# A change to a kernel

A Trainium2 kernel in Tile. Each change is traced through the code before it is run; then its result is given, and at the end why.

## The inputs

From the reference program:

~~~python
kernel_name = 'mk_gnn_resnorm_d1_gnn_r8_db2771'
_drawn_inputs = setup_inputs
def setup_inputs(seed: int=0):
    np.random.seed(seed)
    _w = jnp.asarray
    def _rec_inputs():
        import jax
        import jax.numpy as jnp
        _gk = jax.random.key(seed)
        x = -0.000202 + 1 * jax.random.normal(jax.random.fold_in(_gk, 1), (6250, 128), jnp.float32)
        _s = jax.random.randint(jax.random.fold_in(_gk, 2), (100000,), 0, 6250, jnp.int32)
        _d = jax.random.randint(jax.random.fold_in(_gk, 3), (100000,), 0, 6250, jnp.int32)
        _loop = jnp.arange(6250, dtype=jnp.int32)
        src = jnp.concatenate([_s, _d, _loop])
        dst = jnp.concatenate([_d, _s, _loop])
        _o = jnp.argsort(dst, stable=True)
        src = src[_o]
        dst = dst[_o]
        edge_attr_128 = -6.47781e-05 + 0.999943 * jax.random.normal(jax.random.fold_in(_gk, 11), (206250, 128), jnp.float32)
        return (x, src, dst, edge_attr_128)
    x, src, dst, edge_attr_128 = _rec_inputs()
    def _L0_gnn_setup():
        import jax, jax.numpy as jnp
        import numpy as np
        N_NODES = 6250
        N_EDGES = 200000
        DIM_H = 128
        N_HEADS = 8
        OUT_DIM = DIM_H // N_HEADS
        key = jax.random.key(seed)
        ks = jax.random.split(key, 7)
        scale = 1.0 / np.sqrt(DIM_H)
        return {'h': jax.random.normal(ks[0], (N_NODES, DIM_H), dtype=jnp.float32), 'edge_attr': jax.random.normal(ks[1], (N_EDGES, DIM_H), dtype=jnp.float32), 'WQ': jax.random.normal(ks[2], (DIM_H, DIM_H), dtype=jnp.float32) * scale, 'WK': jax.random.normal(ks[3], (DIM_H, DIM_H), dtype=jnp.float32) * scale, 'WV': jax.random.normal(ks[4], (DIM_H, DIM_H), dtype=jnp.float32) * scale, 'WE': jax.random.normal(ks[5], (DIM_H, DIM_H), dtype=jnp.float32) * scale, 'edge_index': jax.random.randint(ks[6], (2, N_EDGES), 0, N_NODES, dtype=jnp.int64)}
    _L0_gnn_all = _L0_gnn_setup()
    _L0_gnn_in = {k: v for k, v in _L0_gnn_all.items() if k in ('WQ', 'WK', 'WV', 'WE')}
    del _L0_gnn_all
    return {'x': x, 'src': src, 'dst': dst, 'edge_attr_128': edge_attr_128, 'L0_gnn_WQ': _L0_gnn_in['WQ'], 'L0_gnn_WK': _L0_gnn_in['WK'], 'L0_gnn_WV': _L0_gnn_in['WV'], 'L0_gnn_WE': _L0_gnn_in['WE']}
def setup_inputs(seed=0):
    import zlib
    import numpy as np
    out = dict(_drawn_inputs(seed))
    spreads = {}
    factors = {}
    for name, (base, spread) in spreads.items():
        noise = np.random.default_rng([zlib.crc32(name.encode()), seed]).standard_normal(out[name].shape)
        drawn = base * np.exp(spread * noise) if base else spread * noise
        out[name] = jnp.asarray(drawn.astype(out[name].dtype))
    for name, factor in factors.items():
        out[name] = (out[name] * factor).astype(out[name].dtype)
    return out
~~~

## The kernel

This version passes the check below.

~~~python
from contextlib import ExitStack
import concourse.bass as bass
import concourse.tile as tile
from concourse import mybir
from concourse.bass import ds
from concourse._compat import with_exitstack
F32 = mybir.dt.float32
I32 = mybir.dt.int32
BF16 = mybir.dt.bfloat16
U8 = mybir.dt.uint8
AF = mybir.ActivationFunctionType
ALU = mybir.AluOpType
AX = mybir.AxisListType
P = 128
N, E, D, H, DH = 6250, 206250, 128, 8, 16
NT = (E + P - 1) // P
EPAD = NT * P
B = 4
G = 4
HW = 64
HALF = 16
DRIFT = 24
LEFT, RIGHT = 1, 1
XC = LEFT + N + RIGHT
MW = D + H
CH = 8
GB = 13
XB = 12
LOCK = XB + 6
STEP = 3
GLEAD = 2
OHB = 3
TAIL = 8
NX = 7
LAST = NT - TAIL
QL = N // P
HEAD = 132
NG = (NT + G - 1) // G
AHEAD = 2
EB = 6
SLAG = 2
WT = 8
RC = 16
NJ = (NT + WT - 1) // WT
QW = 42
QP = 3
QROWS = QP * QW
QLOOK = 3
QREG = 16
COL0 = 26
COLP = (2,1)
COLN = 16
COLV = 64
COLL = 8
RING = 4096
MR = 3 * WT + 2
QR = 5
SUMS = 8
XT_AT = RING + P
NB = (N + P - 1) // P
def cut_batches():
    out, t = [], 0
    while t < NT:
        k = B
        if t >= NT - TAIL:
            k = 2 if NT - t > 3 else 1
        out.append(range(t, t + k))
        t += k
    return out
def column_tiles():
    batches = cut_batches()
    at = (COL0 + k * COLP[0] // COLP[1] for k in range(len(batches)))
    return [batches[b][-1] for b in at if b < len(batches) and batches[b][-1] < NT - TAIL - 4 * B]
def col_runs(v):
    n = len(column_tiles()) * (P - COLV, COLV)[v]
    return -(-n // (COLN * P))
def column_runs(srcT, v):
    import numpy as np
    cols = srcT.reshape(NT, P)[column_tiles()]
    cols = (cols[:, :P - COLV], cols[:, P - COLV:])[v].ravel()
    runs = np.zeros((col_runs(v) * P, COLN), cols.dtype)
    runs.ravel()[:len(cols)] = cols
    return np.ascontiguousarray(runs.reshape(col_runs(v), P, COLN).transpose(1, 0, 2).reshape(P, -1))
def pair_of(t):
    return (t // (2 * G), t // G % 2) if t < LAST else (NT, 1)
def pair_start(k):
    return (2 * k * G * N + NT // 2) // NT - DRIFT
def window_start(t):
    k, half = pair_of(t)
    return QL * P + HW if k == NT else pair_start(k) + HALF * half
def q_built(j):
    return min(NB, (j * N // NJ + 3 * P - 1) // P)
@with_exitstack
def edge_attention(ctx: ExitStack, tc: tile.TileContext, x, xT, srcT, srcA, srcV, dstT, dstB, dst0, bnd, loB, onB, onQ, eaT,
                   wq, wkv, we, out, kv, qtab, qs, relD, relO):
    nc = tc.nc
    cp = ctx.enter_context(tc.tile_pool(name="const", bufs=1))
    xz = cp.tile([P, XC, 2], F32, name="xz")
    xT_sb = xz[:, :, 0]
    C0 = min(NT, HEAD)
    src_sb = [cp.tile([P, C0], I32, name="src0"), cp.tile([P, max(1, NT - C0)], I32, name="src1")]
    nc.sync.dma_start(src_sb[0], srcT[:, :C0])
    wkv_sb = cp.tile([D, 2 * D], F32, name="wkv_sb")
    nc.scalar.dma_start(wkv_sb, wkv)
    wq_sb = cp.tile([D, D], F32, name="wq_sb")
    we_sb = cp.tile([D, D], F32, name="we_sb")
    nc.scalar.dma_start(we_sb, we)
    nc.scalar.dma_start(wq_sb, wq)
    steps5 = cp.tile([MR, WT * HW], BF16, name="steps5")
    steps_q = cp.tile([QR, QROWS], BF16, name="steps_q")
    nc.sync.dma_start(steps_q, onQ)
    nc.sync.dma_start(steps5, onB)
    ones = cp.tile([P, 1], F32, name="ones")
    nc.vector.memset(ones, 1.0)
    iota_f = cp.tile([P, P], F32, name="iota_f")
    shift = cp.tile([P, 3 * P], F32, name="shift")
    ident = cp.tile([P, P], F32, name="ident")
    onehots = [cp.tile([P, 2, B, P], F32, name=f"onehot{i}") for i in range(OHB)]
    cnt_i = cp.tile([1, 1], I32, name="cnt_i")
    batches = cut_batches()
    nbat = len(batches)
    col_batches = [t // B for t in column_tiles()]
    col_at = [cp.tile([P, col_runs(v), COLN], I32, name=f"col_at{v}") for v in range(2)]
    def src_col(t):
        return src_sb[0][:, t:t + 1] if t < C0 else src_sb[1][:, t - C0:t - C0 + 1]
    with ExitStack() as fast:
        ip = fast.enter_context(tc.tile_pool(name="init", bufs=1))
        ep = fast.enter_context(tc.tile_pool(name="edges", bufs=EB))
        cuts = [XC * i // NX for i in range(NX + 1)]
        for i, (a, b) in enumerate(zip(cuts, cuts[1:])):
            st = ep.tile([P, CH * P], F32, name="ea")
            nc.sync.dma_start(st[:, :b - a], xT[:, a:b])
            if i % 2:
                nc.vector.tensor_copy(xT_sb[:, a:b], st[:, :b - a])
            else:
                nc.scalar.copy(xT_sb[:, a:b], st[:, :b - a])
        lo_sb = ip.tile([P, 2, 2], I32, name="lo_sb")
        nc.scalar.dma_start(lo_sb, loB.rearrange("(g p) h -> p g h", p=P))
        io_i = ip.tile([P, 3 * P], I32, name="io_i")
        nc.gpsimd.iota(io_i, pattern=[[1, 3 * P]], base=-P, channel_multiplier=-1)
        io2 = ip.tile([P, P], I32, name="io2")
        nc.gpsimd.iota(io2, pattern=[[1, P]], base=0, channel_multiplier=0)
        nc.vector.tensor_scalar(shift[:HW], io_i[:HW], 0, None, op0=ALU.is_equal)
        nc.vector.tensor_scalar(shift[HW:], io_i[HW:], HALF - HW, None, op0=ALU.is_equal)
        nc.vector.tensor_scalar(ident, io_i[:, P:2 * P], 0, None, op0=ALU.is_equal)
        for h in range(2):
            for tl in onehots:
                nc.vector.memset(tl[:, h, :, HW - HW * h:P - HW * h], 0.0)
        nc.vector.tensor_copy(iota_f, io2)
        dB_sb = [ip.tile([P, WT * P], I32, name="dB_sb", bufs=1)]
        nc.scalar.dma_start(dB_sb[0][:min(P, NJ)], dstB[:min(P, NJ)])
        bnd_c = ip.tile([P, (NJ + P - 1) // P], I32, name="bnd_c")
        nc.scalar.dma_start(bnd_c, bnd[1:].rearrange("o (g p) -> p (o g)", p=P))
        starts = ip.tile([1, NJ], I32, name="starts")
        nc.scalar.dma_start(starts, dst0)
        bnd_r = ip.tile([1, NJ], I32, name="bnd_r")
        nc.scalar.dma_start(bnd_r, bnd[:1, :NJ])
        nc.vector.tensor_tensor(starts, starts, bnd_r, op=ALU.min)
        nc.vector.tensor_scalar(starts, starts, QP, None, op0=ALU.mult)
        third = ip.tile([P, 1], I32, name="third")
        nc.gpsimd.iota(third, pattern=[[0, 1]], base=0, channel_multiplier=21846)
        nc.vector.tensor_scalar(third, third, 16, None, op0=ALU.arith_shift_right)
        node = ip.tile([P, 1], F32, name="node")
        nc.vector.tensor_copy(node, third)
        cn = ip.tile([P, 16], F32, name="cn")
        nc.vector.memset(cn, 0.0)
        counts = []
        def count(rows, cl, vals, hi):
            nc.vector.tensor_scalar(cl, vals, 0.0, float(hi), op0=ALU.max, op1=ALU.min)
            nc.vector.tensor_tensor(cl, cl, vals, op=ALU.is_equal)
            nc.vector.tensor_reduce(cn[:rows, len(counts):len(counts) + 1], cl, axis=AX.X, op=ALU.add)
            counts.append(rows)
        counted = []
        def from_window(i):
            a, k = i * P, min(P, NJ - i * P)
            if i == len(dB_sb):
                dB_sb.append(ip.tile([P, WT * P], I32, name="dB_sb", bufs=1))
                nc.sync.dma_start(dB_sb[i][:k], dstB[a:a + k])
            d = dB_sb[i]
            w = ip.tile([P, 1], F32, name="wq0", bufs=2)
            nc.vector.tensor_tensor(w[:k], d[:k, :1], bnd_c[:k, i:i + 1], op=ALU.min)
            r = ip.tile([P, WT * P], BF16, name="relq", bufs=1)
            nc.vector.tensor_scalar(r[:k], d[:k], w[:k], None, op0=ALU.subtract)
            nc.sync.dma_start(relD[a:a + k, 0], r[:k])
            cl = ep.tile([P, CH * P], F32, name="ea")
            nc.vector.tensor_tensor(cl[:k], r[:k], r[:k], op=ALU.mult)
            r2 = ip.tile([P, WT * P], BF16, name="relq2", bufs=1)
            nc.scalar.copy(r2[:k], cl[:k])
            nc.sync.dma_start(relD[a:a + k, 1], r2[:k])
            v = ip.tile([P, WT * P], BF16, name="relv", bufs=1)
            nc.vector.tensor_tensor(v[:k], cl[:k], r2[:k], op=ALU.subtract)
            nc.sync.dma_start(relD[a:a + k, 2], v[:k])
            cl = ep.tile([P, CH * P], F32, name="ea")
            u = ip.tile([P, 2, WT * P], BF16, name="relo", bufs=1)
            nc.vector.tensor_tensor(u[:k, 0].rearrange("p (h e) -> p h e", h=2),
                                    d[:k].rearrange("p (h e) -> p h e", h=2),
                                    lo_sb[:k, i, :, None].to_broadcast([k, 2, WT * P // 2]), op=ALU.subtract)
            nc.sync.dma_start(relO[a:a + k, 0], u[:k, 0])
            nc.vector.tensor_tensor(cl[:k], u[:k, 0], u[:k, 0], op=ALU.mult)
            v = ip.tile([P, WT * P], BF16, name="relv", bufs=1)
            nc.scalar.copy(u[:k, 1], cl[:k])
            nc.sync.dma_start(relO[a:a + k, 1], u[:k, 1])
            nc.vector.tensor_tensor(v[:k], cl[:k], u[:k, 1], op=ALU.subtract)
            nc.sync.dma_start(relO[a:a + k, 2], v[:k])
            counted.append((k, u, r))
        def count_window():
            k, u, r = counted.pop(0)
            cl = ep.tile([P, CH * P], F32, name="ea")
            count(k, cl[:k], r[:k], QW - 1)
            count(k, cl[:k], u[:k, 0], HW - 1)
        def late_loads():
            if NT > C0:
                nc.sync.dma_start(src_sb[1], srcT[:, C0:])
        def count_inside():
            nc.vector.tensor_reduce(cn[:, :1], cn, axis=AX.X, op=ALU.add)
            pc = psT.tile([1, 1], F32, name="pc", tag="oT")
            nc.tensor.matmul(pc, cn[:, :1], ones, start=True, stop=True)
            nc.vector.tensor_copy(cnt_i, pc)
        gp = fast.enter_context(tc.tile_pool(name="gather", bufs=GB))
        wp = fast.enter_context(tc.tile_pool(name="work", bufs=3))
        sp = fast.enter_context(tc.tile_pool(name="sums", bufs=7))
        psE = fast.enter_context(tc.tile_pool(name="psE", bufs=1, space=bass.MemoryType.PSUM))
        psQ = fast.enter_context(tc.tile_pool(name="psQ", bufs=1, space=bass.MemoryType.PSUM))
        psT = fast.enter_context(tc.tile_pool(name="psT", bufs=2, space=bass.MemoryType.PSUM))
        psA = fast.enter_context(tc.tile_pool(name="psA", bufs=2, space=bass.MemoryType.PSUM))
        psX = fast.enter_context(tc.tile_pool(name="psX", bufs=1, space=bass.MemoryType.PSUM))
        psM = fast.enter_context(tc.tile_pool(name="psM", bufs=1, space=bass.MemoryType.PSUM))
        rows5 = [cp.tile([MR, P], BF16, name=f"rows5{i}") for i in range(3)]
        for tl in rows5:
            nc.vector.memset(tl, 1.0)
        exp_p = psX.tile([P, 2, B, H], F32, name="exp_p")
        def pair_bank(i, name, shape):
            pool, tag = ((psE, "eps"), (psT, "oT"), (psQ, "qps"), (psT, "oT"))[i % 4]
            return pool.tile(shape, F32, name=name, tag=tag)
        KB = 4
        def table(b0):
            st = ep.tile([P, CH * P], F32, name="ea").rearrange("p (k f) -> p k f", k=KB)
            blocks = range(b0, min(NB, b0 + KB))
            for b in blocks:
                n = min(P, N - b * P)
                ps = pair_bank(b, "kvacc", [P, 2 * D])
                made = nc.tensor.matmul(ps[:n], xT_sb[:, LEFT + b * P:LEFT + b * P + n], wkv_sb,
                                        start=True, stop=True)
                if b % 2:
                    nc.vector.tensor_copy(st[:n, b - b0, :], ps[:n])
                else:
                    nc.scalar.copy(st[:n, b - b0, :], ps[:n])
            full = [b for b in blocks if (b + 1) * P <= N]
            if full:
                nc.sync.dma_start(
                    kv[b0 * P:(b0 + len(full)) * P].rearrange("(b p) f -> p b f", p=P),
                    st[:, :len(full), :])
            if len(full) < len(blocks):
                b = blocks[-1]
                nc.sync.dma_start(kv[b * P:N], st[:N - b * P, b - b0, :])
            return made
        manual = []
        xbs, stores, norms, pending, ready, finished, loaded_x = {}, [], [], [], [], [], set()
        built, qwork, loaded, regs, rels = [], [], {}, [], {}
        def q_rows(q):
            n = min(P, N - q * P)
            ps = psT.tile([P, D], F32, name="qrows", tag="oT")
            nc.tensor.matmul(ps[:n], xT_sb[:, LEFT + q * P:LEFT + q * P + n], wq_sb, start=True, stop=True)
            yield ps
            st = wp.tile([P, QP, D], BF16, name="qst", bufs=2)
            r1 = wp.tile([P, D], F32, name="qr1", bufs=2)
            yield nc.vector.tensor_copy(st[:n, 0, :], ps[:n])
            yield nc.vector.tensor_tensor(r1[:n], ps[:n], st[:n, 0, :], op=ALU.subtract)
            yield nc.vector.tensor_copy(st[:n, 1, :], r1[:n])
            yield nc.vector.tensor_tensor(st[:n, 2, :], r1[:n], st[:n, 1, :], op=ALU.subtract)
            nc.sync.dma_start(qs[q * P * QP:(q * P + n) * QP].rearrange("(p s) f -> p s f", s=QP), st[:n])
            built.append(q)
        def build_q(until, now):
            while qwork or (now and len(built) < until):
                if not qwork:
                    qwork.append(q_rows(len(built)))
                if next(qwork[0], None) is None:
                    qwork.pop()
                if not now:
                    break
        def load_q(j):
            if j >= NJ or j in loaded:
                return
            if j % QREG == 0:
                regs[:] = nc.values_load_multi_w_load_instructions(
                    starts[0:1, j:min(NJ, j + QREG)], engines=(mybir.EngineType.SP,),
                    min_val=0, max_val=(N - QW) * QP,
                    skip_runtime_bounds_check_because="starts are bounded by bnd")[1]
            loaded[j] = wp.tile([QROWS, D], BF16, name="qw", bufs=QLOOK + 2)
            nc.sync.dma_start(loaded[j], qs[ds(regs[j % QREG], QROWS), :])
        rows_q = [cp.tile([QR, WT * P], BF16, name=f"rows_q{i}") for i in range(3)]
        for tl in rows_q:
            nc.vector.memset(tl, 1.0)
        def load_rel(c):
            if c < NJ and c not in rels:
                rels[c] = rows_q[c % 3]
                nc.sync.dma_start(rels[c][:3], relD[c])
        chunks, aggs, sums, st8, expanded = {}, {}, {}, {}, {}
        ohs, ohTs = {}, {}
        def load_chunk(c):
            if c in chunks or c * CH >= NT:
                return
            n = min(CH, NT - c * CH) * P
            tl = ep.tile([P, CH * P], F32, name="ea")
            nc.sync.dma_start(tl[:, :n], eaT[:, c * CH * P:c * CH * P + n])
            chunks[c] = tl
        def ea_tiles(t, n):
            load_chunk(t // CH)
            j = t % CH * P
            return chunks[t // CH][:, j:j + n * P]
        def lag(b):
            return max(STEP, 12 - (b - LOCK) // 16)
        col_tiles, xz_bytes = {}, xz.rearrange("p n z -> p (n z)").bitcast(U8)
        used = [0]
        copied, projected = [0, 0], []
        share = [P - COLV, COLV]
        ahead, read, at_hand = [[], []], [0, 0], [None, None]
        def addresses(v):
            while len(ahead[v]) < 2 and read[v] < len(col_batches) * share[v]:
                r = read[v] // COLN
                read[v] += COLN
                ahead[v].append(nc.values_load_multi_w_load_instructions(
                    col_at[v][r % P:r % P + 1, r // P],
                    engines=((mybir.EngineType.Activation, mybir.EngineType.DVE)[v],),
                    min_val=XT_AT + 8 * LEFT - 4, max_val=XT_AT + 8 * (LEFT + N - 1),
                    skip_runtime_bounds_check_because="edges name nodes")[1])
        def column(at, n, dt):
            at = at.with_bounds(min_val=XT_AT + 8 * LEFT - 4, max_val=XT_AT + 8 * (LEFT + N - 1),
                                guaranteed_mod_val=0, out_of_modulus=4)
            return xz_bytes[:, ds(at - XT_AT, n)].bitcast(dt)
        def due(b, v, part):
            n = int((b + part - 1 - COL0 + COLL) * COLP[1] * share[v] / COLP[0] + 1e-6) // (1 + v) * (1 + v)
            return min(n, len(col_batches) * share[v])
        def copy(v):
            c, (k, i) = copied[v] % COLN, divmod(copied[v], share[v])
            if c == 0:
                addresses(v)
                at_hand[v] = ahead[v].pop(0)
            copied[v] += 1 + v
            if k not in col_tiles:
                col_tiles[k] = wp.tile([P, P], F32, name="xcol", bufs=6)
            to, at = col_tiles[k], at_hand[v]
            if v:
                i += share[0]
                nc.vector.tensor_tensor(to.bitcast(I32)[:, i:i + 2], column(at[c], 8, I32),
                                        column(at[c + 1], 8, I32), op=ALU.bitwise_or)
            else:
                nc.scalar.copy(to[:, i:i + 1], column(at[c], 4, F32))
        def columns(b, part=1.0):
            while copied[0] < due(b, 0, part):
                copy(0)
        def run(b, part):
            if due(b, 1, part) - copied[1] >= COLN // 2:
                for i in range(COLN // 2):
                    if i == COLN // 4:
                        yield
                    if copied[1] < len(col_batches) * share[1]:
                        copy(1)
        def project_columns(b):
            if b not in col_batches:
                return
            g = gathered[b]
            k = col_batches.index(b)
            pk = psT.tile([P, 2 * D], F32, name="colkv", tag="oT")
            nc.tensor.matmul(pk, col_tiles.pop(k), wkv_sb, start=True, stop=True)
            projected.append((g, pk))
        def place_columns():
            while projected:
                g, pk = projected.pop()
                nc.scalar.copy(g[:, B - 1, :], pk)
        def gather(b, made=None):
            rows, f = (x, D) if b < XB else (kv, 2 * D)
            g = gp.tile([P, B, 2 * D], F32, name="kvrows")
            for i, t in enumerate(batches[b]):
                if b in col_batches and i == B - 1:
                    continue
                k = min(P, (E - t * P + 63) // 64 * 64)
                if k < P:
                    nc.vector.memset(g[k:, i, :], 0.0)
                ins = nc.gpsimd.indirect_dma_start(
                    out=g[:k, i, :f], out_offset=None, in_=rows,
                    in_offset=bass.IndirectOffsetOnAxis(ap=src_col(t)[:k], axis=0))
                if i == 0 and b >= LOCK:
                    made = expanded[b - lag(b)]
                if i == 0 and made is not None:
                    tc.add_manual_dep(ins.ins, made.ins.name,
                                      mybir.DependencyInfo(mybir.DependencyClass.Sync, mybir.DependencyReason.DATA),
                                      reason="gathers keep to TensorE's pace")
            return g
        def project(g, n):
            pt = psT.tile([P, B, P], F32, name="xtps", tag="oT")
            for i in range(n):
                nc.tensor.transpose(pt[:, i, :], g[:, i, :D], ident)
            xgT = wp.tile([P, B, P], F32, name="xgT", tag="kq", bufs=2)
            nc.scalar.copy(xgT[:, :n], pt[:, :n])
            for i in range(0, n, 2):
                k = min(2, n - i)
                pk = pair_bank(i // 2, "kvps", [P, 2, 2 * D])
                for j in range(k):
                    nc.tensor.matmul(pk[:, j, :], xgT[:, i + j, :], wkv_sb, start=True, stop=True)
                nc.scalar.copy(g[:, i:i + k, :], pk[:, :k, :])
        def pairs(b):
            return 2 if b % 2 == 0 and b + 1 < nbat and batches[b + 1][-1] < LAST else 1
        def load_rows(c):
            if c < NJ and c not in rows_in:
                rows_in.add(c)
                nc.sync.dma_start(rows5[c % 3][:3 * WT], relO[c].rearrange("r (t e) -> (r t) e", t=WT))
        marks, rows_in = {}, set()
        def stage_0(b):
            if b in ohs:
                return
            t0, n, k = batches[b][0], len(batches[b]), pairs(b)
            m = psT.tile([P, 2 * B, HW], F32, name="marks", tag="oT")
            n_ = n if k == 1 else 2 * B
            i0 = t0 % WT
            nc.tensor.matmul(m[:, :n_].rearrange("p t w -> p (t w)"), rows5[t0 // WT % 3],
                             steps5[:, i0 * HW:(i0 + n_) * HW], start=True, stop=True)
            oh = onehots[used[0] % OHB]
            used[0] += 1
            h = pair_of(t0)[1]
            for i in range(k):
                ohs[b + i] = oh[:, h + i]
            marks[b] = m, oh, h, n, k
        def mark(b):
            if b not in marks:
                return
            m, oh, h, n, k = marks.pop(b)
            base = oh[:, h, :n, HW * h:HW * h + HW]
            if k == 2:
                (p_, *dims) = [list(x) for x in base.ap]
                base = bass.AP(tensor=base.tensor, offset=base.offset, ap=[p_, [B * P + HW, 2], *dims])
                m = m.rearrange("p (k b) w -> p k b w", k=2)
            else:
                m = m[:, :n]
            nc.scalar.activation(base, m, AF.Relu)
        marks_t = {}
        def stage_0t(b):
            if b in marks_t or b in ohTs:
                return
            t0, n = batches[b][0], len(batches[b])
            m = psM.tile([QROWS, B * P], F32, name="marks_t")
            for i in range(0, n * P, WT * P - t0 % WT * P):
                e0 = (t0 * P + i) % (WT * P)
                w = min(n * P - i, WT * P - e0)
                nc.tensor.matmul(m[:, i:i + w], steps_q, rels[(t0 * P + i) // (WT * P)][:, e0:e0 + w], start=True, stop=True)
            marks_t[b] = m, n
        def mark_t(b):
            if b not in marks_t:
                return
            m, n = marks_t.pop(b)
            ohTs[b] = wp.tile([QROWS, B * P], BF16, name="onehotT", bufs=4)
            nc.scalar.activation(ohTs[b][:, :n * P], m[:, :n * P], AF.Relu)
        def stage_a(b, g):
            t0, n = batches[b][0], len(batches[b])
            if b < XB:
                project(g, n)
            ohT = ohTs.pop(b)
            pq = psQ.tile([P, B, D], F32, name="qps")
            for i in range(n):
                expanded[b] = nc.tensor.matmul(pq[:, i, :], ohT[:, i * P:i * P + P], loaded[t0 // WT],
                                               start=True, stop=True)
            pe = psE.tile([P, B, D], F32, name="eps")
            ea = ea_tiles(t0, n)
            for i in range(n):
                nc.tensor.matmul(pe[:, i, :], ea[:, i * P:i * P + P], we_sb, start=True, stop=True)
            st8[b] = [n, g, pq, pe]
        def products(b):
            n, g, pq, pe = st8[b]
            t0 = wp.tile([P, B, D], F32, name="kq", bufs=2)
            nc.vector.tensor_tensor(t0[:, :n], g[:, :n, :D], pq[:, :n], op=ALU.mult)
            yield
            nc.vector.tensor_tensor(t0[:, :n], t0[:, :n], pe[:, :n], op=ALU.mult)
            st8[b] = [n, g, t0]
        def group(b):
            a = b - b % 2
            return [a, a + 1] if pairs(a) == 2 else [b]
        scored, weighed = {}, {}
        def scores(b):
            n, g, t0 = st8[b]
            a = group(b)[0]
            if a == b:
                scored[a] = wp.tile([P, 2, B, H], F32, name="sc", bufs=2)
            nc.vector.tensor_reduce(scored[a][:, b - a, :n], t0[:, :n].rearrange("p b (h d) -> p b h d", h=H),
                                    axis=AX.X, op=ALU.add)
            st8[b] = [n, g]
            yield
            if group(b)[-1] == b:
                sc = scored[a] if a < b else scored[a][:, 0, :n]
                nc.vector.tensor_scalar(sc, sc, -20.0, 20.0, op0=ALU.max, op1=ALU.min)
        def weigh(b):
            a = group(b)[0]
            if group(b)[-1] != b:
                return
            n, sc = st8[b][0], scored.pop(a)
            m = wp.tile([P, 2, B, MW], F32, name="msg", bufs=2)
            if a < b:
                nc.scalar.activation(exp_p, sc, AF.Exp, scale=0.25)
                nc.scalar.activation(m[:, :, :, D:], sc, AF.Exp, scale=0.25)
            else:
                nc.scalar.activation(exp_p[:, b % 2, :n], sc[:, 0, :n], AF.Exp, scale=0.25)
                nc.scalar.activation(m[:, 0, :n, D:], sc[:, 0, :n], AF.Exp, scale=0.25)
            for u in group(b):
                weighed[u] = m[:, u - a]
        def windows(q):
            return [(k, pair_start(k) - q * P) for k in range(min(NT, LAST + 2 * G - 1) // (2 * G))
                    if -HW - HALF < pair_start(k) - q * P < P]
        def add_windows(ps, q, first, stop):
            parts = windows(q)
            for i, (k, s) in enumerate(parts):
                nc.tensor.matmul(ps, shift[:, P - s:2 * P - s], sums[k // 2][:, k % 2],
                                 start=first and i == 0, stop=stop and i == len(parts) - 1)
        fins = {}
        def finish(q):
            ps = psT.tile([P, MW], F32, name="finps", tag="oT")
            add_windows(ps, q, True, True)
            if q % 2 == 0:
                fins[q] = sp.tile([P, 2, MW], F32, name="fin", bufs=2)
            fin = fins[q - q % 2]
            nc.scalar.copy(fin[:, q % 2], ps)
            if q % 2:
                q -= 1
                pending.append(layernorm(nc, sp, fins.pop(q), xbs.pop(q), out, q, 2, stores))
        def messages(b):
            n, g = st8[b]
            nc.vector.tensor_tensor(
                weighed[b][:, :n, :D].rearrange("p b (h d) -> p b h d", h=H),
                g[:, :n, D:].rearrange("p b (h d) -> p b h d", h=H),
                exp_p[:, b % 2, :n, :, None].to_broadcast([P, n, H, DH]), op=ALU.mult)
        def stage_c(b):
            n, m, oh = st8.pop(b)[0], weighed.pop(b), ohs.pop(b)
            for i in range(n):
                t = batches[b][i]
                k, half = pair_of(t)
                q = t * N // NT // P
                if q % 2 == 0 and q < NB and q not in loaded_x:
                    loaded_x.add(q)
                    xbs[q] = load_x(nc, sp, x, q, min(2, NB - q))
                final = k == NT
                u = k if final else k // 2
                first = u not in aggs
                if first:
                    aggs[u] = psA.tile([P, 2, MW], F32, name="agg")
                    if final:
                        add_windows(aggs[u][:, 0], QL, True, False)
                tail = k == NT if t == NT - 1 else pair_of(t + 1)[0] != k
                nc.tensor.matmul(aggs[u][:, 0 if final else k % 2], oh[:, i, :], m[:, i, :],
                                 start=not final and t % (2 * G) == 0, stop=tail)
                if tail and final:
                    norms.extend(late + pending)
                    late.clear()
                    pending.clear()
                    while norms:
                        fill()
                    norms.append(layernorm(nc, sp, aggs.pop(u)[:, :1], xbs.pop(QL), out, QL, 1, stores))
                elif tail and (k % 2 == 1 or t == LAST - 1):
                    sums[u] = sp.tile([P, 2, MW], F32, name="sum", bufs=SUMS)
                    nc.scalar.copy(sums[u][:, :k % 2 + 1], aggs.pop(u)[:, :k % 2 + 1])
                    while len(finished) < QL and all(v // 2 <= u for v, _ in windows(len(finished))):
                        ready.append(len(finished))
                        finished.append(u)
        gathered = {b: gather(b) for b in range(2)}
        for b0 in range(0, NB, KB):
            made = table(b0)
            if b0 < 4 * KB:
                a = XC * b0 // (4 * KB)
                nc.vector.memset(xz[:, a:XC * (b0 + KB) // (4 * KB), 1], 0.0)
            if b0 == 2 * KB:
                load_chunk(0)
            for b in range(len(gathered), min(XB, nbat)):
                if (b - 2 if b < 5 else b) * KB > b0:
                    break
                gathered[b] = gather(b, made=made)
        assert len(gathered) == min(XB, nbat)
        from_window(0)
        build_q(q_built(QLOOK + 2), True)
        for v in range(2):
            nc.sync.dma_start(col_at[v], (srcA, srcV)[v].rearrange("p (r c) -> p r c", c=COLN))
            nc.vector.tensor_scalar(col_at[v], col_at[v], 8, XT_AT + 8 * LEFT, op0=ALU.mult, op1=ALU.add)
        odd = col_at[1].rearrange("p r (c z) -> p (r c) z", z=2)[:, :, 1]
        nc.vector.tensor_scalar(odd, odd, 4, None, op0=ALU.subtract)
        load_rel(0)
        load_rel(1)
        load_rows(0)
        load_rows(1)
        for j in range(QLOOK):
            load_q(j)
        def fill(rows=True):
            if qwork and rows:
                build_q(0, False)
            elif norms and next(norms[0], None) is None:
                norms.pop(0)
        held, late = [], []
        for b in range(nbat + 5):
            on = b < nbat
            if b >= XB and not manual:
                manual.append(fast.enter_context(tc.manual_schedule()))
            held += [(b + SLAG, store) for store in stores]
            stores.clear()
            if held and (held[0][0] <= b or b >= nbat):
                held.pop(0)[1]()
            if b < nbat:
                load_chunk(batches[b][0] // CH + EB - 3)
                if batches[b][0] % WT == 0:
                    load_rows(batches[b][0] // WT + 1)
                    load_rel(batches[b][0] // WT + 2)
                load_q(batches[b][0] // WT + QLOOK)
                g = gathered.pop(b)
                if b == min(XB, nbat - 1):
                    late_loads()
                if b == 14:
                    from_window(1)
                if b == 12:
                    count_window()
                if b == 24:
                    count_window()
                if b == 0:
                    for u in range(min(2, nbat)):
                        stage_0t(u)
                        mark_t(u)
                stage_a(b, g)
                if b + GLEAD < nbat and b + GLEAD not in gathered:
                    gathered[b + GLEAD] = gather(b + GLEAD)
            norms.extend(late)
            late[:] = pending
            pending.clear()
            if b >= nbat:
                norms.extend(late)
                late.clear()
            made = products(b - 1) if 0 <= b - 1 < nbat else iter(())
            summed = scores(b - 2) if 0 <= b - 2 < nbat else iter(())
            next(made, None)
            for _ in run(b, 0.5) if on else ():
                fill(False)
            fill(False)
            next(made, None)
            next(summed, None)
            for _ in run(b, 1.0) if on else ():
                fill()
            fill()
            fill()
            next(summed, None)
            if 0 <= b - 4 < nbat:
                messages(b - 4)
            if 0 <= b - 2 < nbat:
                weigh(b - 2)
            while qwork and b > XB:
                build_q(0, False)
            place_columns()
            if 0 <= b - 2 < nbat:
                stage_0(b - 2)
            if b + 2 < nbat:
                stage_0t(b + 2)
            if b < nbat:
                columns(b)
            mark(b - 2)
            if b + 2 < nbat:
                mark_t(b + 2)
            for _ in range(len(ready) if b >= nbat - 2 else 1):
                if ready:
                    finish(ready.pop(0))
            if b == min(60, nbat):
                count_inside()
            if 0 <= b - 4 < nbat:
                stage_c(b - 4)
            if b < nbat:
                project_columns(b + GLEAD)
                build_q(q_built(min(NJ - 1, batches[b][0] // WT + QLOOK + 2)), True)
                if not qwork and len(built) < q_built(
                        min(NJ - 1, batches[min(nbat - 1, b + 3)][0] // WT + QLOOK + 2)):
                    qwork.append(q_rows(len(built)))
                    next(qwork[0])
            if b == min(80, nbat + 1):
                inside = nc.values_load(cnt_i[0:1, 0:1], min_val=0, max_val=2 * EPAD,
                                        skip_runtime_bounds_check_because="two counts of EPAD edges")
        assert not ready and len(finished) == QL
        norms.extend(late + pending)
        while norms:
            fill()
        for store in [f for _, f in held] + stores:
            store()
    with tc.If(inside != 2 * E):
        any_order(tc, x, xT_sb, srcT, dstT, eaT, wq_sb, we_sb, iota_f, out, kv, qtab)
@with_exitstack
def any_order(ctx, tc, x, xT_sb, srcT, dstT, eaT, wq_sb, we_sb, iota_f, out, kv, qtab):
    nc = tc.nc
    ap = ctx.enter_context(tc.tile_pool(name="any", bufs=1))
    lp = ctx.enter_context(tc.tile_pool(name="anyl", bufs=2))
    ps1 = ctx.enter_context(tc.tile_pool(name="anyps", bufs=2, space=bass.MemoryType.PSUM))
    for b in range(NB):
        n = min(P, N - b * P)
        ps = ps1.tile([P, D], F32, name="qtps")
        nc.tensor.matmul(ps[:n], xT_sb[:, LEFT + b * P:LEFT + b * P + n], wq_sb, start=True, stop=True)
        st = lp.tile([P, D], F32, name="qts")
        nc.scalar.copy(st[:n], ps[:n])
        nc.sync.dma_start(qtab[b * P:b * P + n], st[:n])
    acc = ap.tile([P, NB, MW], F32, name="acc")
    nc.vector.memset(acc, 0.0)
    with tc.For_i(0, NT, 1) as t:
        ea = lp.tile([P, P], F32, name="aea")
        nc.sync.dma_start(ea, eaT[:, ds(t * P, P)])
        si = lp.tile([P, 1], I32, name="asi")
        nc.sync.dma_start(si, srcT[:, ds(t, 1)])
        di = lp.tile([P, 1], I32, name="adi")
        nc.sync.dma_start(di, dstT[:, ds(t, 1)])
        df = lp.tile([P, 1], F32, name="adf")
        nc.vector.tensor_copy(df, di)
        qi = lp.tile([P, 1], I32, name="aqi")
        nc.vector.tensor_scalar(qi, df, 0.0, None, op0=ALU.max)
        g = lp.tile([P, 2 * D], F32, name="ag")
        nc.gpsimd.indirect_dma_start(out=g[:], out_offset=None, in_=kv,
                                     in_offset=bass.IndirectOffsetOnAxis(ap=si[:, 0:1], axis=0))
        gq = lp.tile([P, D], F32, name="agq")
        nc.gpsimd.indirect_dma_start(out=gq[:], out_offset=None, in_=qtab,
                                     in_offset=bass.IndirectOffsetOnAxis(ap=qi[:, 0:1], axis=0))
        pe = ps1.tile([P, D], F32, name="aeps")
        nc.tensor.matmul(pe, ea, we_sb, start=True, stop=True)
        nc.vector.tensor_tensor(gq, gq, g[:, :D], op=ALU.mult)
        nc.vector.tensor_tensor(gq, gq, pe, op=ALU.mult)
        sc = lp.tile([P, H], F32, name="asc")
        nc.vector.tensor_reduce(sc, gq.rearrange("p (h d) -> p h d", h=H), axis=AX.X, op=ALU.add)
        nc.vector.tensor_scalar(sc, sc, -20.0, 20.0, op0=ALU.max, op1=ALU.min)
        m = lp.tile([P, MW], F32, name="amsg")
        nc.scalar.activation(m[:, D:], sc, AF.Exp, scale=0.25)
        nc.vector.tensor_tensor(m[:, :D].rearrange("p (h d) -> p h d", h=H),
                                g[:, D:].rearrange("p (h d) -> p h d", h=H),
                                m[:, D:, None].to_broadcast([P, H, DH]), op=ALU.mult)
        dq = lp.tile([P, NB], F32, name="adq")
        nc.vector.tensor_scalar(dq, iota_f[:, :NB], -float(P), df, op0=ALU.mult, op1=ALU.add)
        oh = lp.tile([P, NB, P], F32, name="aoh", bufs=1)
        nc.vector.tensor_tensor(oh, iota_f[:, None, :].to_broadcast([P, NB, P]),
                                dq[:, :, None].to_broadcast([P, NB, P]), op=ALU.is_equal)
        for b0 in range(0, NB, 3):
            k = min(3, NB - b0)
            pa = ps1.tile([P, 3, MW], F32, name="aagg")
            for b in range(k):
                nc.tensor.matmul(pa[:, b, :], oh[:, b0 + b, :], m, start=True, stop=True)
            nc.vector.tensor_tensor(acc[:, b0:b0 + k, :], acc[:, b0:b0 + k, :], pa[:, :k, :], op=ALU.add)
    for b in range(NB):
        stores = []
        for _ in layernorm(nc, lp, acc[:, b:b + 1, :], load_x(nc, lp, x, b, 1), out, b, 1, stores):
            pass
        stores[0]()
def load_x(nc, sp, x, q, k):
    n = min(P, N - q * P)
    xb = sp.tile([P, k, D], F32, name="xb", bufs=2)
    nc.sync.dma_start(xb[:n], x[q * P:q * P + (k - 1) * P + n].rearrange("(b p) f -> p b f", p=n))
    return xb
def layernorm(nc, sp, agg, xb, out, q, k, stores):
    n = min(P, N - q * P)
    def new(name, *w):
        return sp.tile([P, k, *w], F32, name=name, bufs=2)
    rz, h, st, mv, v, y, vh, w = (new(*a) for a in (
        ("rz", H), ("h", D), ("st", 6), ("mv", 2), ("v", 1), ("y", 1), ("vh", 1), ("w", 1)))
    vec = nc.vector
    yield vec.tensor_scalar(rz[:n], agg[:n, :, D:], 1e-6, None, op0=ALU.add)
    yield vec.reciprocal(rz[:n], rz[:n])
    yield vec.tensor_tensor(h[:n].rearrange("p b (h d) -> p b h d", h=H),
                            agg[:n, :, :D].rearrange("p b (h d) -> p b h d", h=H),
                            rz[:n, :, :, None].to_broadcast([n, k, H, DH]), op=ALU.mult)
    yield vec.tensor_tensor(h[:n], h[:n], xb[:n], op=ALU.add)
    for i in range(k):
        yield vec.bn_stats(st[:n, i], h[:n, i])
    for i in range(k):
        yield vec.bn_aggr(mv[:n, i], st[:n, i])
    yield vec.tensor_scalar(v[:n], mv[:n, :, 1:2], 1e-5, None, op0=ALU.add)
    yield vec.tensor_scalar(y[:n].bitcast(I32), v[:n].bitcast(I32), -0.5, float(0x5F3759DF),
                            op0=ALU.mult, op1=ALU.add)
    yield vec.tensor_scalar(vh[:n], v[:n], -0.5, None, op0=ALU.mult)
    for _ in range(3):
        yield vec.tensor_tensor(w[:n], y[:n], y[:n], op=ALU.mult)
        yield vec.tensor_tensor(w[:n], w[:n], vh[:n], op=ALU.mult)
        yield vec.scalar_tensor_tensor(y[:n], w[:n], 1.5, y[:n], op0=ALU.add, op1=ALU.mult)
    for i in range(k):
        yield vec.tensor_scalar(h[:n, i], h[:n, i], mv[:n, i, 0:1], y[:n, i], op0=ALU.subtract, op1=ALU.mult)
    stores.append(lambda: nc.sync.dma_start(
        out[q * P:q * P + (k - 1) * P + n].rearrange("(b p) f -> p b f", p=n), h[:n]))
def on_rows():
    import ml_dtypes
    import numpy as np
    j = np.arange(HW, dtype=np.float32)
    c = 1 - j * j
    hi = c.astype(ml_dtypes.bfloat16)
    rows = np.zeros((3 * WT + 2, WT, HW), ml_dtypes.bfloat16)
    for t in range(WT):
        rows[t, t], rows[WT + t, t], rows[2 * WT + t, t] = 2 * j, -1, -1
    rows[3 * WT], rows[3 * WT + 1] = hi, c - hi.astype(np.float32)
    return rows.reshape(-1, WT * HW)
def on_rows_q():
    import ml_dtypes
    import numpy as np
    j = (np.arange(QROWS) // QP).astype(np.float32)
    c = 1 - j * j
    hi = c.astype(ml_dtypes.bfloat16)
    return np.stack([2 * j, -np.ones_like(j), -np.ones_like(j), hi.astype(np.float32),
                     c - hi.astype(np.float32)]).astype(ml_dtypes.bfloat16)
def kernel(x, src, dst, edge_attr_128, L0_gnn_WQ, L0_gnn_WK, L0_gnn_WV, L0_gnn_WE):
    import numpy as np
    import concourse.bacc as bacc
    from concourse.bass_utils import run_bass_kernel_spmd
    x = np.ascontiguousarray(x)
    src, dst, ea = np.asarray(src), np.asarray(dst), np.asarray(edge_attr_128)
    xT = np.zeros((D, XC), x.dtype)
    xT[:, LEFT:LEFT + N] = x.T
    srcT = np.zeros(EPAD, src.dtype)
    srcT[:E] = src
    dstT = np.full(EPAD, -1, dst.dtype)
    dstT[:E] = dst
    eaT = np.zeros((D, EPAD), ea.dtype)
    eaT[:, :E] = ea.T
    arrays = {
        "x": x,
        "xT": xT,
        "srcT": np.ascontiguousarray(srcT.reshape(NT, P).T),
        "srcA": column_runs(srcT, 0),
        "srcV": column_runs(srcT, 1),
        "dstT": np.ascontiguousarray(dstT.reshape(NT, P).T),
        "dstB": np.concatenate([dstT, np.full(NJ * WT * P - EPAD, -1, dst.dtype)]).reshape(NJ, WT * P),
        "dst0": np.ascontiguousarray(dstT[None, ::WT * P]),
        "bnd": np.broadcast_to(
            np.array([min(N, P * q_built(j)) - QW for j in range((NJ + P - 1) // P * P)], np.int32),
            (2, (NJ + P - 1) // P * P)).copy(),
        "loB": np.array([window_start(min(g, NG - 1) * G) for g in range((NJ + P - 1) // P * P * 2)],
                        np.int32).reshape(-1, 2),
        "onB": on_rows(),
        "onQ": on_rows_q(),
        "eaT": eaT,
        "wq": np.ascontiguousarray(L0_gnn_WQ),
        "wkv": np.ascontiguousarray(np.concatenate([np.asarray(L0_gnn_WK), np.asarray(L0_gnn_WV)], 1)),
        "we": np.ascontiguousarray(L0_gnn_WE),
    }
    nc = bacc.Bacc("TRN2", target_bir_lowering=False, num_devices=1, dynamic_dma_scratch_size=RING)
    args = {k: nc.dram_tensor(k, a.shape, mybir.dt.from_np(a.dtype), kind="ExternalInput").ap()
            for k, a in arrays.items()}
    args["out"] = nc.dram_tensor("out", (N, D), F32, kind="ExternalOutput").ap()
    args["kv"] = nc.dram_tensor("kv", (N, 2 * D), F32, kind="Internal").ap()
    args["qs"] = nc.dram_tensor("qs", (N * QP, D), BF16, kind="Internal").ap()
    args["relO"] = nc.dram_tensor("relO", (NJ, 3, WT * P), BF16, kind="Internal").ap()
    args["relD"] = nc.dram_tensor("relD", (NJ, 3, WT * P), BF16, kind="Internal").ap()
    args["qtab"] = nc.dram_tensor("qtab", (N, D), F32, kind="Internal").ap()
    with tile.TileContext(nc) as tc:
        edge_attention(tc, **args)
    r = run_bass_kernel_spmd(nc, [arrays], core_ids=[0])
    return r.results[0]["out"]
~~~

## The check

Each version is built for the chip and then run in the instruction-level simulator with its race detector on. The run must end, and the outputs must be finite and agree with the reference within bounds. A version can fail by a data race, a semaphore race, a deadlock, NaN or inf, wrong values, a read of memory that it has not written, or a refusal by the build. The simulator fills memory that was never written with NaN and refuses most reads of bytes that still belong to an earlier tile. Tile gives a tile its slot at its first write; tiles of one tag take their slots in the order in which the code first writes them, while other ready work may be reordered; a deadlock over slots is found when the kernel is built.

## Change 1, to the kernel above

~~~diff
--- before.py
+++ after.py
@@ -48,9 +48,9 @@
 QLOOK = 3
 QREG = 16
 COL0 = 26
-COLP = (2,1)
+COLP = (11,5)
 COLN = 16
-COLV = 64
+COLV = 70
 COLL = 8
 RING = 4096
 MR = 3 * WT + 2
@@ -228,7 +228,7 @@
         rows5 = [cp.tile([MR, P], BF16, name=f"rows5{i}") for i in range(3)]
         for tl in rows5:
             nc.vector.memset(tl, 1.0)
-        exp_p = psX.tile([P, 2, B, H], F32, name="exp_p")
+        exp_p = psX.tile([P, B, H], F32, name="exp_p")
         def pair_bank(i, name, shape):
             pool, tag = ((psE, "eps"), (psT, "oT"), (psQ, "qps"), (psT, "oT"))[i % 4]
             return pool.tile(shape, F32, name=name, tag=tag)
@@ -471,36 +471,20 @@
             yield
             nc.vector.tensor_tensor(t0[:, :n], t0[:, :n], pe[:, :n], op=ALU.mult)
             st8[b] = [n, g, t0]
-        def group(b):
-            a = b - b % 2
-            return [a, a + 1] if pairs(a) == 2 else [b]
-        scored, weighed = {}, {}
         def scores(b):
             n, g, t0 = st8[b]
-            a = group(b)[0]
-            if a == b:
-                scored[a] = wp.tile([P, 2, B, H], F32, name="sc", bufs=2)
-            nc.vector.tensor_reduce(scored[a][:, b - a, :n], t0[:, :n].rearrange("p b (h d) -> p b h d", h=H),
+            sc = wp.tile([P, B, H], F32, name="sc")
+            nc.vector.tensor_reduce(sc[:, :n], t0[:, :n].rearrange("p b (h d) -> p b h d", h=H),
                                     axis=AX.X, op=ALU.add)
-            st8[b] = [n, g]
             yield
-            if group(b)[-1] == b:
-                sc = scored[a] if a < b else scored[a][:, 0, :n]
-                nc.vector.tensor_scalar(sc, sc, -20.0, 20.0, op0=ALU.max, op1=ALU.min)
+            nc.vector.tensor_scalar(sc[:, :n], sc[:, :n], -20.0, 20.0, op0=ALU.max, op1=ALU.min)
+            st8[b] = [n, g, sc]
         def weigh(b):
-            a = group(b)[0]
-            if group(b)[-1] != b:
-                return
-            n, sc = st8[b][0], scored.pop(a)
-            m = wp.tile([P, 2, B, MW], F32, name="msg", bufs=2)
-            if a < b:
-                nc.scalar.activation(exp_p, sc, AF.Exp, scale=0.25)
-                nc.scalar.activation(m[:, :, :, D:], sc, AF.Exp, scale=0.25)
-            else:
-                nc.scalar.activation(exp_p[:, b % 2, :n], sc[:, 0, :n], AF.Exp, scale=0.25)
-                nc.scalar.activation(m[:, 0, :n, D:], sc[:, 0, :n], AF.Exp, scale=0.25)
-            for u in group(b):
-                weighed[u] = m[:, u - a]
+            n, g, sc = st8[b]
+            nc.scalar.activation(exp_p[:, :n], sc[:, :n], AF.Exp, scale=0.25)
+            m = wp.tile([P, B, MW], F32, name="msg")
+            nc.scalar.activation(m[:, :n, D:], sc[:, :n], AF.Exp, scale=0.25)
+            st8[b] = [n, g, m]
         def windows(q):
             return [(k, pair_start(k) - q * P) for k in range(min(NT, LAST + 2 * G - 1) // (2 * G))
                     if -HW - HALF < pair_start(k) - q * P < P]
@@ -521,13 +505,13 @@
                 q -= 1
                 pending.append(layernorm(nc, sp, fins.pop(q), xbs.pop(q), out, q, 2, stores))
         def messages(b):
-            n, g = st8[b]
+            n, g, m = st8[b]
             nc.vector.tensor_tensor(
-                weighed[b][:, :n, :D].rearrange("p b (h d) -> p b h d", h=H),
+                m[:, :n, :D].rearrange("p b (h d) -> p b h d", h=H),
                 g[:, :n, D:].rearrange("p b (h d) -> p b h d", h=H),
-                exp_p[:, b % 2, :n, :, None].to_broadcast([P, n, H, DH]), op=ALU.mult)
+                exp_p[:, :n, :, None].to_broadcast([P, n, H, DH]), op=ALU.mult)
         def stage_c(b):
-            n, m, oh = st8.pop(b)[0], weighed.pop(b), ohs.pop(b)
+            (n, g, m), oh = st8.pop(b), ohs.pop(b)
             for i in range(n):
                 t = batches[b][i]
                 k, half = pair_of(t)
@@ -590,7 +574,7 @@
             elif norms and next(norms[0], None) is None:
                 norms.pop(0)
         held, late = [], []
-        for b in range(nbat + 5):
+        for b in range(nbat + 4):
             on = b < nbat
             if b >= XB and not manual:
                 manual.append(fast.enter_context(tc.manual_schedule()))
@@ -639,20 +623,20 @@
             fill()
             fill()
             next(summed, None)
-            if 0 <= b - 4 < nbat:
-                messages(b - 4)
+            if 0 <= b - 3 < nbat:
+                messages(b - 3)
             if 0 <= b - 2 < nbat:
                 weigh(b - 2)
             while qwork and b > XB:
                 build_q(0, False)
             place_columns()
-            if 0 <= b - 2 < nbat:
-                stage_0(b - 2)
+            if 0 <= b - 1 < nbat:
+                stage_0(b - 1)
             if b + 2 < nbat:
                 stage_0t(b + 2)
             if b < nbat:
                 columns(b)
-            mark(b - 2)
+            mark(b - 1)
             if b + 2 < nbat:
                 mark_t(b + 2)
             for _ in range(len(ready) if b >= nbat - 2 else 1):
@@ -660,8 +644,8 @@
                     finish(ready.pop(0))
             if b == min(60, nbat):
                 count_inside()
-            if 0 <= b - 4 < nbat:
-                stage_c(b - 4)
+            if 0 <= b - 3 < nbat:
+                stage_c(b - 3)
             if b < nbat:
                 project_columns(b + GLEAD)
                 build_q(q_built(min(NJ - 1, batches[b][0] // WT + QLOOK + 2)), True)
~~~

### Trace

1. The diff, hunk by hunk.
- `COLP` (2,1) → (11,5): changes `column_tiles`, `col_batches`, `col_runs` and the rate in `due`.
- `COLV` 64 → 70: `share` becomes [58, 70], which sets `srcA`, `srcV`, `col_at` and the columns of `xcol`.
- `exp_p` in `psX` shrinks to `[P, B, H]`, one copy.
- `group`, `scored` and `weighed` go. `sc` and `msg` become per-batch tiles with the pool's `bufs=3`.
- `messages` and `stage_c` take `m` from `st8`.
- The loop runs `nbat + 4` trips.
- `messages` and `stage_c` move to b-3; `stage_0` and `mark` move to b-1.

2. Sizes. NT = 1612 (206377 // 128), LAST = 1604. There are 401 batches of four tiles. The tail of 8 cuts as 2, 2, 2, 1, 1, so nbat = 406. A column batch needs 4b+3 < 1588, so b ≤ 396. With 26 + 11k//5 the batches are 26, 28, 30, 32, 34, 37, 39, ..., and k ≤ 168 gives 26 + 369 = 395. That makes 169 column tiles. Totals: ScalarE 169·58 = 9802 columns, VectorE 169·70 = 11830. `col_runs` is 5 for 9802/2048 (was 6) and 6 for 11830/2048 (was 6). SBUF use falls: `msg` goes from 2·4352 to 3·2176 bytes and `sc` from 512 to 384.

3. Is `exp_p` overwritten before it is read? In trip b, `messages(b - 3)` is traced before `weigh(b - 2)`. Trip 2: `weigh(0)` writes. Trip 3: `messages(0)` reads, then `weigh(1)` writes. Each read sees its own batch, and Tile tracks the read-then-write on the one tile. For tail batches both sides use `[:, :n]`. ScalarE and VectorE share the bank, and Tile serialises two engines on one bank within a tensor.

4. `st8` flow. `products(b-1)` leaves `[n, g, t0]`. One trip later `scores` sets `[n, g, sc]` at the second `next(summed, None)`, which stands before `weigh(b - 2)`. `weigh` sets `[n, g, m]`, and the next trip runs `messages`, then `stage_c`. The last trip is b = 409, and `stage_c(406)` is skipped; `stage_c(405)` ran at b = 408. An `sc` is written and read inside one trip. A `msg` lives two trips against three slots, so no slot cycle forms.

5. One-hot buffers. `stage_0(0)` at trip 1 covers batches 0 and 1, `mark(0)` writes `onehots[0]`, and `stage_c` reads it at trips 3 and 4. With OHB = 3 the buffer is written again by `mark(6)` at trip 7. `pairs(400)` is 1, since batch 401 ends at 1605 ≥ LAST. Batches 400 to 405 then take one buffer each: written at u+1, read at u+3, rewritten by batch u+3 at trip u+4. Pair 398/399 is read until trip 402, and its buffer returns with batch 402 at trip 403. Every read comes before the rewrite.

6. `rows5`. `load_rows(c)` is issued at trip 2(c-1), at the top of the trip. `stage_0(2c)` reads `rows5[c % 3]` at trip 2c+1. The next load into that buffer is c+3, at trip 2c+4. In the tail, chunk 200 serves batches 400 to 402 and chunk 201 (loaded at trip 400) serves 403 to 405. No load c ≥ 202 = NJ is issued, so both contents stay in place.

7. PSUM tag `oT` (2 slots). `marks` is still written by `stage_0` and released by `mark` in the same trip, only with the parity of the trip changed. `colkv` is made at the end of trip b and read by `place_columns` in trip b+1 ahead of `stage_0`. A `qrows` tile can be live beside it. It is drained by `while qwork and b > XB` before `place_columns`. Column batches start at 26 > XB, so at `stage_0` both are released. For b ≤ 12 only `qrows` can be held, which leaves one slot, and `project` at b < XB rotates through it as before. With the tag's write order: trip b+1 `project` takes `xtps` and `kvps` (i//2 = 1) while `qrows` waits on VectorE reads, which depend only on its own matmul. No cycle follows.

8. ScalarE columns. Tile k is popped by `project_columns(b + 2)` at trip b = 24 + ⌊2.2k⌋, after `columns(b)`. `due(b,0,1.0)` = int((b-18)·290/11). It must reach 58(k+1), so (6 + ⌊2.2k⌋)/2.2 ≥ k+1. The worst fraction is 0.8: 5.2/2.2 = 2.36 ≥ 1. The columns are complete with a margin of more than one tile.

9. VectorE columns. `run` is called twice a trip, and each call copies at most `COLN // 2` = 8 pairs, 16 columns. The cap is 32 a trip. The rate asked is 350/11 = 31.8 a trip, below the cap. A call fires when `due - copied[1] >= 8`. At (18, 1.0) due = 0. At (19, 0.5) due = 15 → 14, so it fires and copied = 16. At (19, 1.0) due = 30 and copied becomes 32. After any call `due - copied` stays small: a skip needs a gap under 8, and the next half adds about 16, so the gap stays under 24. At trip 24, due = 190 and copied = 192 ≥ 70. At trip 393 (k = 168), the uncapped figure is 375·31.8 = 11931, capped to 11830.

10. Does the last partial run fire? `copied[1]` moves in 16s, and 11830 = 739·16 + 6. So `copied[1]` reaches 11824 with 6 columns left. `due` ends in `min(n, len(col_batches) * share[v])`, so it never exceeds 11830. The gate `due(b, 1, part) - copied[1] >= COLN // 2` then reads 6 ≥ 8, which is false on every later call. The tile count needs a recheck: 168·11//5 = 369, b = 395, last tile 1583 < 1588. For k = 169, 1859//5 = 371, b = 397, tile 1591, excluded. The count of 169 stands, and 169·70 = 11830. In the passing code the share of 64 is a multiple of 16, so no remainder arose.

11. Consequence. Tile k = 168 starts at VectorE index 11760. Indices 64 to 69 of it are never copied, which are columns 58+64 = 122 to 127 of that `xcol`. At trip 393, `nc.tensor.matmul(pk, col_tiles.pop(k), wkv_sb, ...)` reads all 128 columns. `xcol` has `bufs=6`, and tile 168 reuses a slot, so those 24 bytes per partition still belong to an earlier tile. The simulator refuses such a read.

12. Other places. Pair writes `i:i + 2` stay inside a tile since 58 and 70 are even, and 16-column runs keep the even/odd address pairing of `odd`. Six `xcol` slots suffice: copies lead the pop by about 2.7 tiles, so at most four are live. Address rows reach r = 739, within `col_at[1]` of 6·128 rows.

13. Weighing. The pipeline shift closes in steps 3 to 7, and the build meets no new operand or space problem. The fault of steps 10 and 11 is fixed by the traced program and occurs on every schedule. The forecast is a refused read of columns 122 to 127 of the last `xcol` tile by the `colkv` matmul near the end of the run.

Verdict before the run: it reads memory that it has not written, or goes out of bounds (chance of passing: 3 in 100).

### Result

The version read memory that it had not written, or went out of bounds.

~~~text
RuntimeError: Attempt to read data for sbuf tensor xcol_80821 (id: 3014) accessed memory that's potentially conflicting with
  - xcol_78016 (line 341, id: 2923)
~~~

## Trying a fix

Steps 10 and 11 found this: xcol_80821 is likely tile 168, whose six uncopied columns still belong to xcol_78016, likely tile 162 in the same slot. A repair must let the gate pass the final remainder, keeping `COLV = 70` and the pacing of full groups.

~~~diff
--- before.py
+++ after.py
@@ -351,5 +351,6 @@
                 copy(0)
         def run(b, part):
-            if due(b, 1, part) - copied[1] >= COLN // 2:
+            left = len(col_batches) * share[1] - copied[1]
+            if due(b, 1, part) - copied[1] >= min(COLN // 2, max(1, left)):
                 for i in range(COLN // 2):
                     if i == COLN // 4:
~~~

With 6 columns left the gate asks for 6. `due` reaches its cap of 11830 at the second call of trip 390, so three pairs finish tile 168 before the pop at trip 393. Address row 739 lies within 768 rows, and earlier groups keep their gate. At zero left, `max(1, left)` keeps it shut. The remaining risk is a fault in the tail trips that the refused read hid; the margins of steps 5 and 6 make that unlikely. Chance of passing: 88 in 100.

The patched version passed the check.

The run confirms that the refused read came from the unissued remainder; the patched version was not run on a chip. The patch cures the fault: the three missing pairs are now written before `project_columns` reads the tile. It adds no order and gives up no part of the change. The ScalarE side needs no such mend, since `columns` copies one column at a time until `due` is met.

## Why change 1 failed

The rule comes from the code: `run` issues VectorE columns in groups of 16 behind a gate of 8, while `due` is capped at the total. A last group smaller than the gate is therefore never issued.

The same gate stood in the original kernel, where 186·64 = 11904 = 744·16 left no remainder.

By the code a chip would be harmed too: six edges of tile 1583 would take K and V from stale columns of other nodes (not run).

The trace in hindsight. Step 10 decided the case, and step 11 carried it to the read in a reused `xcol` slot; both hold.

The patched version differs from the failing one only in the gate of `run`, and it passes. That settles, in the simulator, the doubts of steps 3 to 6 on the single `exp_p`, the one-hot buffers and `rows5`; those of steps 7 and 12 on the `oT` slots and the six `xcol` slots were settled when the kernel was built.

To carry over. When a change alters the constants that set a work total (here `COLP` and `COLV`) and the work is issued in fixed chunks behind a minimum-backlog gate, compute the total modulo the chunk. Check that a remainder smaller than the gate is still issued before the tile is read whole.
